# Rework of the prologue that prepares the first Mamba unit: its projection chunks rotate over four PSUM banks in a new order, with matching changes on the tensor and scalar engines

A Trainium2 kernel in raw Bass, reviewed for correctness before it was run.

## The reference

~~~python
import numpy as np
import jax
import jax.numpy as jnp
def _softmax(x, axis=-1):
    return jax.nn.softmax(x, axis=axis)
def _gelu(x):
    return jax.nn.gelu(x, approximate=True)
def _silu(x):
    return jax.nn.silu(x)
def _sigmoid(x):
    return jax.nn.sigmoid(x)
def _layernorm(x, axis=-1, eps=1e-05):
    m = jnp.mean(x, axis=axis, keepdims=True)
    v = jnp.var(x, axis=axis, keepdims=True)
    return (x - m) / jnp.sqrt(v + eps)
def _scatter_add(tgt, idx, src, axis=0):
    return tgt.at[idx].add(src)
def _segment_sum(src, seg, n):
    return jax.ops.segment_sum(src, seg, n)
kernel_name = 'mk_xattn_seq_d2_seqx_r4_ff131f'
def setup_inputs(seed: int=0):
    np.random.seed(seed)
    _w = jnp.asarray
    def _rec_inputs():
        import jax
        import jax.numpy as jnp
        _rk = jax.random.key(seed)
        x = -0.000929 + 1 * jax.random.normal(jax.random.fold_in(_rk, 1), (4, 512, 256), jnp.float32)
        _lenS = 512 - jax.random.randint(jax.random.fold_in(_rk, 7), (4,), 0, max(1, 512 // 4) + 1, jnp.int32)
        _lenS2 = 64 - jax.random.randint(jax.random.fold_in(_rk, 8), (4,), 0, max(1, 64 // 4) + 1, jnp.int32)
        _ctx_768P = jax.random.normal(jax.random.fold_in(_rk, 11), (4, 16, 192), jnp.float32)
        _ctx_768c = jax.random.dirichlet(jax.random.fold_in(_rk, 511), 0.3 * jnp.ones((16,), jnp.float32), (4, 64))
        _ctx_768t = jnp.einsum('bsk,bkd->bsd', _ctx_768c, _ctx_768P)
        _ctx_768t = _ctx_768t * jax.lax.rsqrt(jnp.mean(jnp.square(_ctx_768t)) + 1e-12) * 0.953939
        ctx_768 = -0.00286756 + 0.998052 * (_ctx_768t + 0.3 * jax.random.normal(jax.random.fold_in(_rk, 611), (4, 64, 192), jnp.float32))
        return (x, ctx_768)
    x, ctx_768 = _rec_inputs()
    def _L0_xattn_setup():
        import jax, jax.numpy as jnp
        import numpy as np
        B_, S_, P_, D_ = (2, 128, 64, 256)
        L_ = 4
        DI_ = 2 * D_
        DS_ = 16
        DC_ = 4
        DR_ = D_ // 16
        PCD_ = 192
        def rmsnorm(x, w, eps=1e-05):
            return x * jax.lax.rsqrt(jnp.mean(x * x, axis=-1, keepdims=True) + eps) * w
        def mamba_block(x, ip_w, cw, cb, xp_w, dtp_w, dtp_b, A_log, Dp, op_w):
            B, S, _ = x.shape
            xz = jnp.einsum('bsd,ed->bse', x, ip_w)
            xi, z = jnp.split(xz, 2, axis=-1)
            xt = xi.transpose(0, 2, 1)
            conv = jax.lax.conv_general_dilated(xt, cw[:, None, :], (1,), [(DC_ - 1, 0)], feature_group_count=DI_) + cb[:, None]
            xi = jax.nn.silu(conv.transpose(0, 2, 1))
            xdbl = jnp.einsum('bse,fe->bsf', xi, xp_w)
            dt, Bm, Cm = jnp.split(xdbl, [DR_, DR_ + DS_], axis=-1)
            dt = jax.nn.softplus(jnp.einsum('bsr,er->bse', dt, dtp_w) + dtp_b)
            A = -jnp.exp(A_log)
            dA = jnp.exp(dt[..., None] * A)
            dBu = dt[..., None] * Bm[:, :, None, :] * xi[..., None]
            def step(h, t):
                da, dbu, c = t
                h = da * h + dbu
                return (h, jnp.einsum('bes,bs->be', h, c))
            h0 = jnp.zeros((B, DI_, DS_), x.dtype)
            _, ys = jax.lax.scan(step, h0, (dA.transpose(1, 0, 2, 3), dBu.transpose(1, 0, 2, 3), Cm.transpose(1, 0, 2)))
            y = ys.transpose(1, 0, 2) + xi * Dp
            y = y * jax.nn.silu(z)
            return jnp.einsum('bse,de->bsd', y, op_w)
        key = jax.random.key(seed)
        ks = jax.random.split(key, 12)
        n = lambda k, s, sc=0.02: jax.random.normal(k, s, dtype=jnp.float32) * sc
        A_log = jnp.log(jnp.broadcast_to(jnp.arange(1, DS_ + 1, dtype=jnp.float32), (L_, DI_, DS_)))
        return {'x': jax.random.normal(ks[0], (B_, S_, D_), dtype=jnp.float32), 'prepend_cond': jax.random.normal(ks[1], (B_, P_, PCD_), dtype=jnp.float32), 'pre_w1': n(ks[2], (PCD_, D_)), 'pre_w2': n(ks[3], (D_, D_)), 'norm_w': jnp.ones((L_, D_), jnp.float32), 'in_proj_w': n(ks[4], (L_, 2 * DI_, D_)), 'conv_w': n(ks[5], (L_, DI_, DC_), 0.1), 'conv_b': jnp.zeros((L_, DI_), jnp.float32), 'x_proj_w': n(ks[6], (L_, DR_ + 2 * DS_, DI_)), 'dt_proj_w': n(ks[7], (L_, DI_, DR_), 0.1), 'dt_proj_b': jax.random.uniform(ks[8], (L_, DI_), jnp.float32, -4.0, -2.0), 'A_log': A_log, 'D_param': jnp.ones((L_, DI_), jnp.float32), 'out_proj_w': n(ks[9], (L_, D_, DI_)), 'final_norm_w': jnp.ones((D_,), jnp.float32)}
    _L0_xattn_all = _L0_xattn_setup()
    _L0_xattn_in = {k: v for k, v in _L0_xattn_all.items() if k in ('pre_w1', 'pre_w2', 'norm_w', 'in_proj_w', 'conv_w', 'conv_b', 'x_proj_w', 'dt_proj_w', 'dt_proj_b', 'A_log', 'D_param', 'out_proj_w', 'final_norm_w')}
    del _L0_xattn_all
    def _L1_xattn_setup():
        import jax, jax.numpy as jnp
        import numpy as np
        DIM1, DIM2, H = (256, 192, 16)
        HID = 4 * DIM1
        EPS = 1e-05
        def layernorm(x, w, b):
            mu = jnp.mean(x, axis=-1, keepdims=True)
            var = jnp.mean((x - mu) ** 2, axis=-1, keepdims=True)
            return (x - mu) * jax.lax.rsqrt(var + EPS) * w + b
        key = jax.random.key(seed)
        ks = jax.random.split(key, 12)
        s1 = 1.0 / np.sqrt(DIM1)
        s2 = 1.0 / np.sqrt(DIM2)
        sh = 1.0 / np.sqrt(HID)
        return {'x': jax.random.normal(ks[0], (4, 256, DIM1), jnp.float32), 'y': jax.random.normal(ks[1], (4, 256, DIM2), jnp.float32), 'ln1_w': jnp.ones((DIM1,), jnp.float32), 'ln1_b': jnp.zeros((DIM1,), jnp.float32), 'ln2_w': jnp.ones((DIM2,), jnp.float32), 'ln2_b': jnp.zeros((DIM2,), jnp.float32), 'ln3_w': jnp.ones((DIM1,), jnp.float32), 'ln3_b': jnp.zeros((DIM1,), jnp.float32), 'Wq': jax.random.uniform(ks[2], (DIM1, DIM1), jnp.float32, -s1, s1), 'Wkv': jax.random.uniform(ks[3], (DIM2, 2 * DIM1), jnp.float32, -s2, s2), 'Wproj': jax.random.uniform(ks[4], (DIM1, DIM1), jnp.float32, -s1, s1), 'bproj': jnp.zeros((DIM1,), jnp.float32), 'W1': jax.random.uniform(ks[5], (DIM1, HID), jnp.float32, -s1, s1), 'b1': jnp.zeros((HID,), jnp.float32), 'W2': jax.random.uniform(ks[6], (HID, DIM1), jnp.float32, -sh, sh), 'b2': jnp.zeros((DIM1,), jnp.float32)}
    _L1_xattn_all = _L1_xattn_setup()
    _L1_xattn_in = {k: v for k, v in _L1_xattn_all.items() if k in ('ln1_w', 'ln1_b', 'ln2_w', 'ln2_b', 'ln3_w', 'ln3_b', 'Wq', 'Wkv', 'Wproj', 'bproj', 'W1', 'b1', 'W2', 'b2')}
    del _L1_xattn_all
    return {'x': x, 'ctx_768': ctx_768, 'L0_xattn_pre_w1': _L0_xattn_in['pre_w1'], 'L0_xattn_pre_w2': _L0_xattn_in['pre_w2'], 'L0_xattn_norm_w': _L0_xattn_in['norm_w'], 'L0_xattn_in_proj_w': _L0_xattn_in['in_proj_w'], 'L0_xattn_conv_w': _L0_xattn_in['conv_w'], 'L0_xattn_conv_b': _L0_xattn_in['conv_b'], 'L0_xattn_x_proj_w': _L0_xattn_in['x_proj_w'], 'L0_xattn_dt_proj_w': _L0_xattn_in['dt_proj_w'], 'L0_xattn_dt_proj_b': _L0_xattn_in['dt_proj_b'], 'L0_xattn_A_log': _L0_xattn_in['A_log'], 'L0_xattn_D_param': _L0_xattn_in['D_param'], 'L0_xattn_out_proj_w': _L0_xattn_in['out_proj_w'], 'L0_xattn_final_norm_w': _L0_xattn_in['final_norm_w'], 'L1_xattn_ln1_w': _L1_xattn_in['ln1_w'], 'L1_xattn_ln1_b': _L1_xattn_in['ln1_b'], 'L1_xattn_ln2_w': _L1_xattn_in['ln2_w'], 'L1_xattn_ln2_b': _L1_xattn_in['ln2_b'], 'L1_xattn_ln3_w': _L1_xattn_in['ln3_w'], 'L1_xattn_ln3_b': _L1_xattn_in['ln3_b'], 'L1_xattn_Wq': _L1_xattn_in['Wq'], 'L1_xattn_Wkv': _L1_xattn_in['Wkv'], 'L1_xattn_Wproj': _L1_xattn_in['Wproj'], 'L1_xattn_bproj': _L1_xattn_in['bproj'], 'L1_xattn_W1': _L1_xattn_in['W1'], 'L1_xattn_b1': _L1_xattn_in['b1'], 'L1_xattn_W2': _L1_xattn_in['W2'], 'L1_xattn_b2': _L1_xattn_in['b2']}
def reference(x, ctx_768, L0_xattn_pre_w1, L0_xattn_pre_w2, L0_xattn_norm_w, L0_xattn_in_proj_w, L0_xattn_conv_w, L0_xattn_conv_b, L0_xattn_x_proj_w, L0_xattn_dt_proj_w, L0_xattn_dt_proj_b, L0_xattn_A_log, L0_xattn_D_param, L0_xattn_out_proj_w, L0_xattn_final_norm_w, L1_xattn_ln1_w, L1_xattn_ln1_b, L1_xattn_ln2_w, L1_xattn_ln2_b, L1_xattn_ln3_w, L1_xattn_ln3_b, L1_xattn_Wq, L1_xattn_Wkv, L1_xattn_Wproj, L1_xattn_bproj, L1_xattn_W1, L1_xattn_b1, L1_xattn_W2, L1_xattn_b2):
    import jax
    import jax.numpy as jnp
    def _L0_xattn_ref(x, prepend_cond, pre_w1, pre_w2, norm_w, in_proj_w, conv_w, conv_b, x_proj_w, dt_proj_w, dt_proj_b, A_log, D_param, out_proj_w, final_norm_w):
        import jax, jax.numpy as jnp
        import numpy as np
        B_, S_, P_, D_ = (2, 128, 64, 256)
        L_ = 4
        DI_ = 2 * D_
        DS_ = 16
        DC_ = 4
        DR_ = D_ // 16
        PCD_ = 192
        def rmsnorm(x, w, eps=1e-05):
            return x * jax.lax.rsqrt(jnp.mean(x * x, axis=-1, keepdims=True) + eps) * w
        def mamba_block(x, ip_w, cw, cb, xp_w, dtp_w, dtp_b, A_log, Dp, op_w):
            B, S, _ = x.shape
            xz = jnp.einsum('bsd,ed->bse', x, ip_w)
            xi, z = jnp.split(xz, 2, axis=-1)
            xt = xi.transpose(0, 2, 1)
            conv = jax.lax.conv_general_dilated(xt, cw[:, None, :], (1,), [(DC_ - 1, 0)], feature_group_count=DI_) + cb[:, None]
            xi = jax.nn.silu(conv.transpose(0, 2, 1))
            xdbl = jnp.einsum('bse,fe->bsf', xi, xp_w)
            dt, Bm, Cm = jnp.split(xdbl, [DR_, DR_ + DS_], axis=-1)
            dt = jax.nn.softplus(jnp.einsum('bsr,er->bse', dt, dtp_w) + dtp_b)
            A = -jnp.exp(A_log)
            dA = jnp.exp(dt[..., None] * A)
            dBu = dt[..., None] * Bm[:, :, None, :] * xi[..., None]
            def step(h, t):
                da, dbu, c = t
                h = da * h + dbu
                return (h, jnp.einsum('bes,bs->be', h, c))
            h0 = jnp.zeros((B, DI_, DS_), x.dtype)
            _, ys = jax.lax.scan(step, h0, (dA.transpose(1, 0, 2, 3), dBu.transpose(1, 0, 2, 3), Cm.transpose(1, 0, 2)))
            y = ys.transpose(1, 0, 2) + xi * Dp
            y = y * jax.nn.silu(z)
            return jnp.einsum('bse,de->bsd', y, op_w)
        p = jax.nn.silu(prepend_cond @ pre_w1) @ pre_w2
        h = jnp.concatenate([p, x], axis=1)
        for l in range(L_):
            h = h + mamba_block(rmsnorm(h, norm_w[l]), in_proj_w[l], conv_w[l], conv_b[l], x_proj_w[l], dt_proj_w[l], dt_proj_b[l], A_log[l], D_param[l], out_proj_w[l])
        h = rmsnorm(h, final_norm_w)
        return h[:, P_:, :]
    def _L1_xattn_ref(x, y, ln1_w, ln1_b, ln2_w, ln2_b, ln3_w, ln3_b, Wq, Wkv, Wproj, bproj, W1, b1, W2, b2):
        import jax, jax.numpy as jnp
        import numpy as np
        DIM1, DIM2, H = (256, 192, 16)
        HID = 4 * DIM1
        EPS = 1e-05
        def layernorm(x, w, b):
            mu = jnp.mean(x, axis=-1, keepdims=True)
            var = jnp.mean((x - mu) ** 2, axis=-1, keepdims=True)
            return (x - mu) * jax.lax.rsqrt(var + EPS) * w + b
        B, N1, C1 = x.shape
        hd = C1 // H
        scale = hd ** (-0.5)
        xn = layernorm(x, ln1_w, ln1_b)
        yn = layernorm(y, ln2_w, ln2_b)
        q = (xn @ Wq).reshape(B, N1, H, hd).transpose(0, 2, 1, 3)
        kv = (yn @ Wkv).reshape(B, y.shape[1], 2, H, hd)
        k = kv[:, :, 0].transpose(0, 2, 1, 3)
        v = kv[:, :, 1].transpose(0, 2, 1, 3)
        attn = jax.nn.softmax(jnp.einsum('bhqd,bhkd->bhqk', q, k) * scale, axis=-1)
        o = jnp.einsum('bhqk,bhkd->bhqd', attn, v).transpose(0, 2, 1, 3).reshape(B, N1, C1)
        x = x + (o @ Wproj + bproj)
        h = jax.nn.gelu(layernorm(x, ln3_w, ln3_b) @ W1 + b1, approximate=False)
        x = x + (h @ W2 + b2)
        return x
    x = _L0_xattn_ref(x, ctx_768, L0_xattn_pre_w1, L0_xattn_pre_w2, L0_xattn_norm_w, L0_xattn_in_proj_w, L0_xattn_conv_w, L0_xattn_conv_b, L0_xattn_x_proj_w, L0_xattn_dt_proj_w, L0_xattn_dt_proj_b, L0_xattn_A_log, L0_xattn_D_param, L0_xattn_out_proj_w, L0_xattn_final_norm_w)
    x = _L1_xattn_ref(x, ctx_768, L1_xattn_ln1_w, L1_xattn_ln1_b, L1_xattn_ln2_w, L1_xattn_ln2_b, L1_xattn_ln3_w, L1_xattn_ln3_b, L1_xattn_Wq, L1_xattn_Wkv, L1_xattn_Wproj, L1_xattn_bproj, L1_xattn_W1, L1_xattn_b1, L1_xattn_W2, L1_xattn_b2)
    return x
_drawn_inputs = setup_inputs
def setup_inputs(seed=0):
    import zlib
    import numpy as np
    out = dict(_drawn_inputs(seed))
    spreads = {'L0_xattn_norm_w': (1.0, 0.6),
     'L0_xattn_conv_b': (0.0, 0.8),
     'L0_xattn_D_param': (1.0, 0.6),
     'L0_xattn_final_norm_w': (1.0, 0.2),
     'L1_xattn_ln1_w': (1.0, 0.6),
     'L1_xattn_ln1_b': (0.0, 2.0),
     'L1_xattn_ln2_w': (1.0, 0.2),
     'L1_xattn_ln2_b': (0.0, 0.278),
     'L1_xattn_ln3_w': (1.0, 0.2),
     'L1_xattn_ln3_b': (0.0, 0.417),
     'L1_xattn_bproj': (0.0, 0.1),
     'L1_xattn_b1': (0.0, 0.1),
     'L1_xattn_b2': (0.0, 0.1)}
    factors = {'L0_xattn_pre_w1': 8.0,
     'L0_xattn_pre_w2': 8.0,
     'L0_xattn_in_proj_w': 5.808,
     'L0_xattn_conv_w': 8.0,
     'L0_xattn_x_proj_w': 8.0,
     'L0_xattn_dt_proj_w': 8.0,
     'L0_xattn_dt_proj_b': 8.0,
     'L0_xattn_A_log': 8.0,
     'L0_xattn_out_proj_w': 5.781}
    for name, (base, spread) in spreads.items():
        noise = np.random.default_rng([zlib.crc32(name.encode()), seed]).standard_normal(out[name].shape)
        drawn = base * np.exp(spread * noise) if base else spread * noise
        out[name] = jnp.asarray(drawn.astype(out[name].dtype))
    for name, factor in factors.items():
        out[name] = (out[name] * factor).astype(out[name].dtype)
    return out
~~~

## The kernel before

This version passed the check below.

Parts that the change does not touch are left out, as marked.

~~~python
from contextlib import ExitStack
import concourse.bass as bass
from concourse import mybir
F32 = mybir.dt.float32
BF16 = mybir.dt.bfloat16
U32 = mybir.dt.uint32
ALU = mybir.AluOpType
ACT = mybir.ActivationFunctionType
AX_X = mybir.AxisListType.X
P = 128
B = 4
S = 512
PRE = 64
T = PRE + S
HALF = T // 2
D = 256
KD = D // P
DC = 192
KC = 2
PC = DC // KC
DI = 2 * D
ET = DI // P
NS = 16
R = D // 16
NX = R + 2 * NS
TAPS = 4
L = 4
UNITS = L * B
W = ET * T
BANK = 512
EPS = 1e-5
SMALL = 2.0 ** -6
HEADS = 16
HD = D // HEADS
GH = 8
HID = 4 * D
KH = HID // P
LN_EXP = "natural_log_exp_and_others"
SLOTS = 4
def mamba_xattn_kernel(nc, xT, ctxT, pre_w1, pre_w2, norm_w, in_w, conv_w, conv_b, x_w, dt_w, dt_b,
                       a_log, d_skip, out_w, fin_w, ln1, ln2, ln3, wq, wkv, wproj, bproj, w1, b1, w2, b2,
                       outT):
    with ExitStack() as top:
        def sb(name, shape, dt=F32, ctx=top):
            return ctx.enter_context(nc.sbuf_tensor(name, shape, dt))
        def sem(name):
            return top.enter_context(nc.semaphore(name))
# ... lines 48 to 54 left out
def mamba_layers(nc, top, h, ones, ident, xT, ctxT, pre_w1, pre_w2, norm_w, in_w, conv_w, conv_b,
                 x_w, dt_w, dt_b, a_log, d_skip, out_w):
    with ExitStack() as ctx:
        def sb(name, shape, dt=F32):
            return ctx.enter_context(nc.sbuf_tensor(name, shape, dt))
        def psum(name, shape):
            return ctx.enter_context(nc.psum_tensor(name, shape, F32))
        def sem(name):
            return top.enter_context(nc.semaphore(name))
        w_in = sb("w_in", [P, KD, 2 * DI])
        w_out = sb("w_out", [P, ET, D])
        w_x = sb("w_x", [P, ET, NX])
        w_dt = sb("w_dt", [NX, DI])
        NPA = ET * TAPS + ET + ET + KD
        par_all = sb("par_all", [P, L, NPA])
# ... lines 70 to 78 left out
        sz = [sb(f"sz{p}", [P, ET, T]) for p in range(2)]
        dt = [sb(f"dt{p}", [P, ET, T]) for p in range(2)]
        u = [sb(f"u{p}", [P, ET, T]) for p in range(2)]
        bcs = [sb(f"bcs{p}", [3 * 2 * NS, T], BF16) for p in range(2)]
# ... lines 83 to 88 left out
        rstd = sb("rstd", [P, T])
        xdbl = rstd[0:NX, :]
        eps = sb("eps", [P, 1])
        carrier = sb("carrier", [P, 1])
# ... lines 93 to 102 left out
        p1 = flat1[:, 512:512 + KD * B * PRE].rearrange("p (k t) -> p k t", k=KD)
        y_ps = psum("y_ps", [P, 5 * BANK])
        bc_ps = psum("bc_ps", [P, 2, BANK])
        pj_ps = psum("pj_ps", [P, BANK])
        x_in = sem("x_in")
        pre_in = sem("pre_in")
# ... lines 109 to 136 left out
        dtx_ok = sem("dtx_ok")
        sp_act = sem("sp_act")
        sp_op = sem("sp_op")
        ser_op = sem("ser_op")
        u_ok = sem("u_ok")
        bc_mm = sem("bc_mm")
        b_ok = sem("b_ok")
        c_ok = sem("c_ok")
        dA_ok = sem("dA_ok")
        dbu_ok = sem("dbu_ok")
        scanned = sem("scanned")
        c_mul = sem("c_mul")
        y_mm = sem("y_mm")
        y_out = sem("y_out")
        y_skip = sem("y_skip")
        gated = sem("gated")
        op_mm = sem("op_mm")
        op_out = sem("op_out")
        res_ok = sem("res_ok")
        SP_ACT, SER, PART = 6, 10, 5
        PLAN = ((0, None, (0,)), (0, "ss", (0, 1)), (2, "xi", (0, 1, 2)), (3, "xi", (3, 4)), (4, "xi", (5,)), (4, "op", (0,)),
                (5, "xi", (6,)), (5, "op", (1,)), (6, "xi", (7,)), (6, "op", (2,)), (7, "z", (0,)), (7, "op", (3,)),
                (8, "z", (1, 2, 3)), (9, "z", (4, 5)), (9, "xp", (0,)), (10, "xp", (1,)), (10, "dt", (0, 1)),
                (11, "dt", (2, 3)), (11, "z", (6,)), (12, "dt", (4, 5)), (13, "z", (7,)), (13, "dt", (6, 7)))
        plan = [[(kind, c) if kind else None for at, kind, cs in PLAN if at == n for c in cs] for n in range(NS)]
        KINDS = {"ss": (ss_mm, ln_ms, 2), "xi": (xi_mm, xraw_ok, 2 * ET), "z": (z_mm, z_copied, 2 * ET),
                 "xp": (xp_mm, xdbl_ok, 2), "dt": (dt_mm, dtx_ok, 2 * ET), "op": (op_mm, op_out, 2 * KD)}
        DA_SLOT = [n % 3 for n in range(NS - 1)] + [1]
        DA_PREV = [max(m for m in range(-NS, n) if DA_SLOT[m % NS] == DA_SLOT[n]) for n in range(NS)]
        DECAYS = [(1,), (2, 3)] + [(n + 2,) for n in range(2, NS - 2)] + [(), (NS,)]
        CONVS = (3, 4, 6, 7)
        LAG = 2
        hs = lambda half: slice(HALF * half, HALF * half + HALF)
        def chunks(i, ahead):
            has_op = not (isinstance(i, int) and i < 1)
            return [[m if m and (has_op if m[0] == "op" else ahead) else None for m in step] for step in plan]
        def of_unit(i, m):
            return i - 1 if m[0] == "op" else i + 1
        def made(i, m):
            return KINDS[m[0]][0], KINDS[m[0]][2] * of_unit(i, m) + m[1] + 1
        def emptied(i, m):
            return KINDS[m[0]][1], KINDS[m[0]][2] * of_unit(i, m) + m[1] + 1
        def over_units(eng, unit):
            unit(0, 0, True)
            with eng.Fori(0, (UNITS - 2) // 2) as j:
                unit(2 * j + 1, 1, True)
                unit(2 * j + 2, 0, True)
            unit(UNITS - 1, (UNITS - 1) % 2, False)
        block = ctx.enter_context(nc.Block())
        @block.sync
        def _(sp):
            sp.dma_start(cT, ctxT.rearrange("(k p) t -> p k t", p=PC)).then_inc(pre_in, 16)
            sp.dma_start(pw1, pre_w1.rearrange("(k p) d -> p k d", p=PC)).then_inc(pre_in, 16)
            sp.dma_start(pw2, pre_w2.rearrange("(k p) d -> p k d", p=P)).then_inc(pre_in, 16)
            o = 0
            for src, n in ((conv_w, ET * TAPS), (conv_b, ET), (dt_b, ET), (norm_w, KD)):
                sp.dma_start(par_all[:, :, o:o + n], src.rearrange("p (l e) -> p l e", l=L)).then_inc(par_in, 16)
                o += n
            sp.dma_start(h[:, 0, :, PRE:T], xT[0:P].rearrange("p (b t) -> p b t", b=B)).then_inc(x_in, 16)
            sp.dma_start(h[:, 1, :, PRE:T], xT[P:D].rearrange("p (b t) -> p b t", b=B)).then_inc(x_in, 16)
            def load_a(l):
                sp.dma_start(w_in[:], in_w[l].rearrange("(k p) e -> p k e", p=P)).then_inc(wA_in, 16)
                sp.dma_start(w_x[:], x_w[l].rearrange("(k p) e -> p k e", p=P)).then_inc(wA_in, 16)
                sp.dma_start(w_dt[2 * NS:NX, :], dt_w[l]).then_inc(wA_in, 16)
            def load_o(l):
                sp.dma_start(w_out[:], out_w[l].rearrange("(k p) e -> p k e", p=P)).then_inc(wO_in, 16)
# ... lines 203 to 213 left out
        def _(pool):
# ... lines 215 to 224 left out
            def gate(m, p):
                pool.wait_ge(y_skip, m + 1)
                pool.wait_ge(sz_ok, m + 1)
                nc.gpsimd.tensor_tensor(xc[p][:], dt[p][:], sz[p][:], ALU.mult).then_inc(gated, 1)
            def residual(m, p):
                pool.wait_ge(op_out, 2 * KD * (m + 1))
                t = h[:, :, m % B, :]
                nc.gpsimd.tensor_tensor(t, t, dt[p][:, 0:KD, :], ALU.add).then_inc(res_ok, 1)
            def scaled_input(k, p, g):
                e = slice(2 * g, 2 * g + 2)
                pool.wait_ge(sp_op, 2 * k + g + 1)
                nc.gpsimd.tensor_tensor(u[p][:, e, :], dt[p][:, e, :], xc[p][:, e, :],
                                        ALU.mult).then_inc(u_ok, 1)
            def unit(i, p, ahead):
                q = 1 - p
                before = not (isinstance(i, int) and i == 0)
                for n in range(NS):
                    s = n % SLOTS
                    if ahead and n in (14, 15):
                        scaled_input(i + 1, q, n - 14)
                    pool.wait_ge(c_ok, NS * i + n + 1)
                    pool.wait_ge(scanned, NS * i + n + 1)
                    nc.gpsimd.tensor_tensor(st[s][:], st[s][:], Cs[s][:].unsqueeze(1).broadcast_to([P, ET, T]),
                                            ALU.mult).then_inc(c_mul, 1)
                    if before and n == 3:
                        gate(i - 1, q)
                    if before and n == 9:
                        residual(i - 1, q)
            scaled_input(0, 0, 0)
            scaled_input(0, 0, 1)
            over_units(pool, unit)
            last = UNITS - 1
            gate(last, last % 2)
            residual(last, last % 2)
        @block.tensor
        def _(pe):
            def chunk(i, q, m, before):
                kind, c = m
                half, et = c % 2, c // 2
                o = pj_ps[:, 0:HALF]
                if before:
                    pe.wait_ge(*emptied(*before))
                if kind == "ss":
                    if c == 0:
                        pe.wait_ge(squares, i + 2)
                    pairs = [(ones[:], sq[:, kd, hs(half)]) for kd in range(KD)]
                elif kind in ("xi", "z"):
                    if m == ("xi", 0):
                        pe.wait_ge(xn_ok, i + 2)
                        pe.wait_ge(wA_in, 48 * ((i + 1) // B + 1))
                    col = (et + (ET if kind == "z" else 0)) * P
                    pairs = [(w_in[:, kd, col:col + P], xn[:, kd, hs(half)]) for kd in range(KD)]
                elif kind == "xp":
                    if c == 0:
                        pe.wait_ge(xc_ok, i + 2)
                    o = pj_ps[0:NX, 0:HALF]
                    pairs = [(w_x[:, e, :], xc[q][:, e, hs(half)]) for e in range(ET)]
                elif kind == "dt":
                    pairs = [(w_dt[2 * NS:NX, et * P:et * P + P], xdbl[2 * NS:NX, hs(half)])]
                elif kind == "op":
                    if c == 0:
                        pe.wait_ge(gated, i)
                        pe.wait_ge(wO_in, 16 * ((i - 1) // B + 1))
                    pairs = [(w_out[:, e, et * P:et * P + P], xc[q][:, e, hs(half)]) for e in range(ET)]
                for n, (lhsT, rhs) in enumerate(pairs):
                    mm = nc.tensor.matmul(o, lhsT, rhs, start=n == 0, stop=n == len(pairs) - 1)
                mm.then_inc(KINDS[kind][0], 1)
            def with_before(i, ahead):
                before = (i - 1, ("dt", 2 * ET - 1)) if not (isinstance(i, int) and i < 0) else None
                out = []
                for step in chunks(i, ahead):
                    out.append([])
                    for m in step:
                        out[-1].append(m and (m, before))
                        before = (i, m) if m else before
                return out
            def spread(i, p, n, which):
                if which == 0:
                    if n == 0:
                        pe.wait_ge(part_op, PART * (i + 1))
                    if not (isinstance(i, int) and i == 0 and n == 0):
                        pe.wait_ge(c_ok, NS * i + n)
                else:
                    pe.wait_ge(b_ok, NS * i + n + 1)
                row = which * NS + n
                for half in range(2):
                    mm = nc.tensor.matmul(bc_ps[:, half, 0:HALF], pick[:, row:row + 1].broadcast_to([96, P]),
                                          bcs[p][:, hs(half)], start=True, stop=True)
                mm.then_inc(bc_mm, 1)
            def state_sum(i, n, cs):
                if n == 0 and 0 in cs:
                    if not (isinstance(i, int) and i == 0):
                        pe.wait_ge(y_out, i)
                if 0 in cs:
                    pe.wait_ge(c_mul, NS * i + n + 1)
                s = st[n % SLOTS][:].rearrange("p e t -> p (e t)")
                for c in cs:
                    lo, hi = c * BANK, min(W, (c + 1) * BANK)
                    mm = nc.tensor.matmul(y_ps[:, lo:hi], ident[:], s[:, lo:hi], start=n == 0, stop=n == NS - 1)
                if 4 in cs:
                    mm.then_inc(y_mm, 1)
            def unit(i, p, ahead):
                q = 1 - p
                steps = with_before(i, ahead)
                for n in range(NS):
                    todo = [(lambda m=m: chunk(i, q, *m)) if m else (lambda: None) for m in steps[n]]
                    todo += [lambda: None] * (3 - len(todo))
                    go = n < NS - 1 or ahead
                    nxt = (i, p, n + 1) if n < NS - 1 else (i + 1, q, 0)
                    old = (i, n - LAG) if n >= LAG else (i - 1, n - LAG + NS)
                    have = n >= LAG or not (isinstance(i, int) and i == 0)
                    todo[0]()
                    if go:
                        spread(*nxt, 1)
                    if have:
                        state_sum(*old, (0, 1, 2))
                    todo[1]()
                    if have:
                        state_sum(*old, (3, 4))
                    if n < NS - 2 or ahead:
                        spread(*((i, p, n + 2) if n < NS - 2 else (i + 1, q, n + 2 - NS)), 0)
                    todo[2]()
            pe.wait_ge(pre_in, 48)
            for m in range(KD):
                for k in range(KC):
                    mm = nc.tensor.matmul(y_ps[:, m * BANK:m * BANK + B * PRE], pw1[:, k, m * P:m * P + P],
                                          cT[:, k, :], start=k == 0, stop=k == KC - 1)
                mm.then_inc(pre_mm, 1)
            pe.wait_ge(pre_act, KD)
            for m in range(KD):
                for k in range(KD):
                    mm = nc.tensor.matmul(y_ps[:, (2 + m) * BANK:(2 + m) * BANK + B * PRE],
                                          pw2[:, k, m * P:m * P + P], p1[:, k, :],
                                          start=k == 0, stop=k == KD - 1)
                mm.then_inc(pre_mm, 1)
            pe.wait_ge(zeroed, 5)
            pe.wait_ge(consts, 6)
            for step in with_before(-1, True):
                for m in step:
                    if m:
                        chunk(-1, 0, *m)
            spread(0, 0, 0, 0)
            spread(0, 0, 0, 1)
            spread(0, 0, 1, 0)
            over_units(pe, unit)
            for n in range(NS - LAG, NS):
                state_sum(UNITS - 1, n, range(5))
            for c in range(2 * KD):
                chunk(UNITS, (UNITS - 1) % 2, ("op", c),
                      (UNITS, ("op", c - 1)) if c else (UNITS - 1, ("op", 2 * KD - 1)))
        @block.scalar
        def _(act):
            def take_chunk(i, q, m):
                kind, c = m
                half, et = c % 2, c // 2
                k = i + 1
                src = pj_ps[:, 0:HALF]
                func, bias = ACT.Copy, 0.0
                act.wait_ge(*made(i, m))
                if kind == "ss":
                    if c == 0 and not (isinstance(k, int) and k == 0):
                        act.wait_ge(xn_ok, k)
                    dst, func, bias = rstd[:, hs(half)], ACT.Ln, eps[:, 0:1]
                elif kind == "xi":
                    dst = xraw[et][:, hs(half)]
                elif kind == "z":
                    if c == 0 and not (isinstance(k, int) and k < 2):
                        act.wait_ge(gated, k - 1)
                    dst = sz[q][:, et, hs(half)]
                elif kind == "xp":
                    if c == 0 and not (isinstance(k, int) and k == 0):
                        act.wait_ge(part_op, PART * k)
                        act.wait_ge(dt_mm, 2 * ET * k)
                    src, dst = pj_ps[0:NX, 0:HALF], xdbl[:, hs(half)]
                elif kind == "dt":
                    if c == 0:
                        act.wait_ge(xc_ok, k + 1)
                    dst, func, bias = u[q][:, et, hs(half)], ACT.Identity, dtb(et)
                elif kind == "op":
                    dst = dt[q][:, et, hs(half)]
                nc.scalar.activation(dst, src, func, bias=bias).then_inc(KINDS[kind][1], 1)
            def take_y(m, p):
                act.wait_ge(y_mm, NS * (m + 1))
                act.wait_ge(dA_ok, NS * (m + 1))
                nc.scalar.activation(dt[p][:].rearrange("p e t -> p (e t)"), y_ps[:, 0:W],
                                     ACT.Copy).then_inc(y_out, 1)
            def square(k, bsel):
                if not (isinstance(k, int) and k < 2):
                    act.wait_ge(scanned, NS * (k - 2) + 6)
                if not (isinstance(k, int) and k == 0):
                    act.wait_ge(sp_op, 2 * k)
                nc.scalar.activation(sq, h[:, :, bsel, :], ACT.Square).then_inc(squares, 1)
            def finish_rstd(k):
                act.wait_ge(ln_ms, 2 * k + 2)
                nc.scalar.activation(rstd[:], rstd[:], ACT.Exp, scale=-0.5).then_inc(rstd_ok, 1)
            def silu_z(k, p):
                act.wait_ge(z_copied, 2 * ET * k + 2 * ET)
                nc.scalar.activation(sz[p][:], sz[p][:], ACT.Silu).then_inc(sz_ok, 1)
                nc.scalar.preload_act_table_set(LN_EXP)
            def silu_xc(k, p):
                act.wait_ge(conv_op, TAPS * ET * (k + 1))
                if not (isinstance(k, int) and k < 2):
                    act.wait_ge(op_mm, 2 * KD * (k - 1))
                nc.scalar.activation(xc[p][:], u[p][:], ACT.Silu).then_inc(xc_ok, 1)
                nc.scalar.preload_act_table_set(LN_EXP)
            def softplus(k, p, g):
                e = slice(2 * g, 2 * g + 2)
                act.wait_ge(dtx_ok, 2 * ET * k + ET * (g + 1))
                if g == 1:
                    act.wait_ge(z_mm, 2 * ET * (k + 1))
                else:
                    if not (isinstance(k, int) and k < 2):
                        act.wait_ge(res_ok, k - 1)
                nc.scalar.activation(wexp[:, e, :], u[p][:, e, :], ACT.Abs).then_inc(sp_act, 1)
                act.wait_ge(sp_act, SP_ACT * k + 3 * g + 1)
                nc.scalar.activation(wexp[:, e, :], wexp[:, e, :], ACT.Exp, scale=-1.0).then_inc(sp_act, 1)
                act.wait_ge(sp_act, SP_ACT * k + 3 * g + 2)
                nc.scalar.activation(dt[p][:, e, :], wexp[:, e, :], ACT.Ln, bias=1.0).then_inc(sp_act, 1)
            def decay(i, p, n, ets):
                if 0 in ets:
                    if n == 0:
                        act.wait_ge(sp_op, 2 * (i + 1))
                        if not (isinstance(i, int) and i == 0):
                            act.wait_ge(dA_ok, NS * i)
                        layer = i // B
                        nc.scalar.activation(nega[:], nega_all[:, layer, :], ACT.Copy).then_inc(nega_cur, 1)
                        act.wait_ge(nega_cur, i + 1)
                    if not (isinstance(i, int) and i == 0 and DA_PREV[n] < 0):
                        act.wait_ge(scanned, NS * i + DA_PREV[n] + 1)
                for et in ets:
                    a = nc.scalar.activation(dA[DA_SLOT[n]][:, et, 1:T], dt[p][:, et, 1:T], ACT.Exp,
                                             scale=nega[:, et * NS + n:et * NS + n + 1])
                if ET - 1 in ets:
                    a.then_inc(dA_ok, 1)
            def take_row(i, n, which):
                act.wait_ge(bc_mm, 2 * (NS * i + n) + which + 1)
                if which == 0:
                    if not (isinstance(i, int) and i == 0 and n < 2):
                        act.wait_ge(dbu_ok, NS * i + n - 1)
                    dst, ok = Bs[n % 2], b_ok
                else:
                    if not (isinstance(i, int) and i == 0 and n < SLOTS):
                        act.wait_ge(c_mul, NS * i + n - SLOTS + 1)
                    dst, ok = Cs[n % SLOTS], c_ok
                nc.scalar.activation(dst[:].rearrange("p (a c) -> p a c", a=2), bc_ps[:, :, 0:HALF],
                                     ACT.Copy).then_inc(ok, 1)
            def after_step(k, p, n):
                if n == 0:
                    finish_rstd(k)
                elif n == 8:
                    silu_xc(k, p)
                elif n == 11:
                    softplus(k, p, 0)
                elif n == 13:
                    softplus(k, p, 1)
                elif n == 14:
                    silu_z(k, p)
            def unit(i, p, ahead):
                q = 1 - p
                steps = chunks(i, ahead)
                for n in range(NS):
                    nxt = (i, p, n + 1) if n < NS - 1 else (i + 1, q, 0)
                    go = n < NS - 1 or ahead
                    if n == 0 and ahead:
                        square(i + 1, (i + 1) % B)
                    todo = [(lambda m=m: take_chunk(i, q, m)) if m else (lambda: None) for m in steps[n]]
                    todo += [lambda: None] * (3 - len(todo))
                    if n == LAG and not (isinstance(i, int) and i == 0):
                        take_y(i - 1, q)
                    ahd = [(i, p, m) if m < NS else (i + 1, q, 0) for m in DECAYS[n] if m < NS or ahead]
                    for m in ahd[:1]:
                        decay(*m, (0,))
                    todo[0]()
                    if go:
                        take_row(nxt[0], nxt[2], 1)
                    for m in ahd[:1]:
                        decay(*m, (1, 2))
                    todo[1]()
                    for m in ahd[:1]:
                        decay(*m, (3,))
                    if n < NS - 2 or ahead:
                        take_row(*((i, n + 2) if n < NS - 2 else (i + 1, n + 2 - NS)), 0)
                    todo[2]()
                    for m in ahd[1:]:
                        decay(*m, range(ET))
                    if ahead:
                        after_step(i + 1, q, n)
            for m in range(KD):
                act.wait_ge(pre_mm, m + 1)
                nc.scalar.activation(p1[:, m, :], y_ps[:, m * BANK:m * BANK + B * PRE],
                                     ACT.Silu).then_inc(pre_act, 1)
            nc.scalar.preload_act_table_set(LN_EXP)
            act.wait_ge(par_in, 96)
            nc.scalar.activation(nega_all[:], nega_all[:], ACT.Exp).then_inc(a_exp, 1)
            act.wait_ge(h_pre, KD)
            act.wait_ge(x_in, 32)
            act.wait_ge(zeroed, 5)
            square(0, 0)
            for n, step in enumerate(chunks(-1, True)):
                for m in step:
                    if m:
                        take_chunk(-1, 0, m)
                after_step(0, 0, n)
            act.wait_ge(a_neg, 1)
            take_row(0, 0, 0)
            decay(0, 0, 0, (0, 1, 2, 3))
            take_row(0, 0, 1)
            take_row(0, 1, 0)
            over_units(act, unit)
            take_y(UNITS - 1, (UNITS - 1) % 2)
            for c in range(2 * KD):
                take_chunk(UNITS, (UNITS - 1) % 2, ("op", c))
        @block.vector
        def _(dve):
            def copy_params(k):
                if not (isinstance(k, int) and k == 0):
                    dve.wait_ge(dtx_ok, 2 * ET * k)
                nc.vector.tensor_copy(par[:], par_all[:, k // B, :]).then_inc(par_cur, 1)
                dve.wait_ge(par_cur, k + 1)
            def norm(k):
                dve.wait_ge(rstd_ok, k + 1)
                for kd in range(KD):
                    a = nc.vector.scalar_tensor_tensor(out=xn[:, kd, :], in0=h[:, kd, k % B, :], scalar=nw(kd),
                                                       in1=rstd[:], op0=ALU.mult, op1=ALU.mult)
                a.then_inc(xn_ok, 1)
            def skip(m, p):
                dve.wait_ge(y_out, m + 1)
                for et in range(ET):
                    a = nc.vector.scalar_tensor_tensor(out=dt[p][:, et, :], in0=xc[p][:, et, :],
                                                       scalar=dskip[:, m // B, et:et + 1],
                                                       in1=dt[p][:, et, :], op0=ALU.mult, op1=ALU.add)
                a.then_inc(y_skip, 1)
            def conv(k, p, et):
                if et == 0 and not (isinstance(k, int) and k < 2):
                    dve.wait_ge(dbu_ok, NS * (k - 1))
                dve.wait_ge(xraw_ok, 2 * (ET * k + et) + 2)
# ... lines 561 to 569 left out
            def split(k, p):
                n = 2 * NS
                dve.wait_ge(xdbl_ok, 2 * k + 2)
                if not (isinstance(k, int) and k < 2):
                    dve.wait_ge(c_ok, NS * (k - 1))
                part = [bcs[p][n * j:n * j + n, :] for j in range(3)]
                src = xdbl[0:n, :]
                for j in range(3):
                    nc.vector.tensor_copy(part[j], src).then_inc(part_op, 1)
                    dve.wait_ge(part_op, PART * k + 2 * j + 1)
                    if j < 2:
                        nc.vector.tensor_tensor(rest, src, part[j], ALU.subtract).then_inc(part_op, 1)
                        dve.wait_ge(part_op, PART * k + 2 * j + 2)
                        src = rest
            def softplus(k, p, g, ops):
                e = slice(2 * g, 2 * g + 2)
                w, s, l, x = wexp[:, e, :], ser[:, e, :], dt[p][:, e, :], u[p][:, e, :]
                if 0 in ops:
                    dve.wait_ge(sp_act, SP_ACT * k + 3 * g + 3)
# ... lines 589 to 596 left out
                if 3 in ops:
                    dve.wait_ge(ser_op, SER * k + 5 * g + 3)
                    nc.vector.tensor_scalar(w, w, SMALL, None, ALU.is_lt).then_inc(ser_op, 1)
                if 4 in ops:
                    dve.wait_ge(ser_op, SER * k + 5 * g + 4)
# ... lines 602 to 607 left out
            def unit(i, p, ahead):
                q = 1 - p
                first = isinstance(i, int) and i == 0
                for n in range(NS):
                    s = n % SLOTS
                    dve.wait_ge(b_ok, NS * i + n + 1)
                    if n == 0:
                        dve.wait_ge(u_ok, 2 * (i + 1))
                    if not (first and n < SLOTS):
                        dve.wait_ge(y_mm, NS * i + n - SLOTS + 1)
                    nc.vector.tensor_tensor(st[s][:], u[p][:], Bs[n % 2][:].unsqueeze(1).broadcast_to([P, ET, T]),
# ... lines 619 to 625 left out
                    nc.vector.tensor_tensor_scan(f, dA[DA_SLOT[n]][:].rearrange("p e t -> p (e t)"), f, 0.0,
                                                 ALU.mult, ALU.add).then_inc(scanned, 1)
                    if n == 2 and not first:
                        skip(i - 1, q)
                    if ahead:
                        if n == 1:
                            norm(i + 1)
                        if n in CONVS:
                            conv(i + 1, q, CONVS.index(n))
                        if n == 11:
                            split(i + 1, q)
                        for g, ops in {13: ((0, range(6)),),
                                       14: ((1, range(6)),)}.get(n, ()):
                            softplus(i + 1, q, g, ops)
            nc.vector.memset(ones[:], 1.0 / D).then_inc(zeroed, 1)
            nc.vector.memset(dA[0][:, :, 0:1], 0.0).then_inc(zeroed, 1)
# ... lines 642 to 645 left out
            for m in range(KD):
                dve.wait_ge(pre_mm, KD + m + 1)
                nc.vector.tensor_copy(h[:, m, :, 0:PRE],
                                      y_ps[:, (2 + m) * BANK:(2 + m) * BANK + B * PRE].rearrange(
                                          "p (b t) -> p b t", b=B)).then_inc(h_pre, 1)
            dve.wait_ge(a_exp, 1)
            nc.vector.tensor_scalar(nega_all[:], nega_all[:], -1.0, None, ALU.mult).then_inc(a_neg, 1)
            dve.wait_ge(par_in, 96)
            dve.wait_ge(x_in, 32)
# ... lines 655 to 663 left out
def attention_block(nc, top, h, ones, ident, ctxT, fin_w, ln1, ln2, ln3, wq, wkv, wproj, bproj,
                    w1, b1, w2, b2, outT):
    with ExitStack() as ctx:
        def sb(name, shape, dt=F32):
            return ctx.enter_context(nc.sbuf_tensor(name, shape, dt))
        def psum(name, shape):
            return ctx.enter_context(nc.psum_tensor(name, shape, F32))
        def sem(name):
            return top.enter_context(nc.semaphore(name))
        CT = B * PRE
        QT = S // P
        G = D // P
        PAIRS = HEADS // 2
        PG = GH // 2
        SCALE = HD ** -0.5
# ... lines 679 to 750 left out
        USES = ([("ms", "act"), ("mean1", "dve"), ("var1", "act")] + [(f"q{m}", "act") for m in range(G)]
                + [(f"o{g}", "act") for g in range(G)] + [(f"p{m}", "dve") for m in range(KD)]
                + [("mean3", "dve"), ("var3", "act"), ("pad", None)])
        MLP = KH + KD
        NAMES = [u for u, _ in USES]
        N_USES = len(USES) - 1
        N_ACT = sum(e == "act" for _, e in USES)
        N_DVE = sum(e == "dve" for _, e in USES)
# ... lines 759 to 764 left out
        def taken(b, use):
# ... lines 766 to 768 left out
            return (by_act, N_ACT * b + n) if who == "act" else (by_dve, N_DVE * b + n)
        def before(use):
            at = NAMES.index(use) - 2
            ago = 0 if at >= 0 else 1
# ... lines 773 to 780 left out
        def _(sp):
# ... lines 782 to 784 left out
            for t, src in ((fin_s, fin_w), (ln1_s, ln1), (ln3_s, ln3), (bp_s, bproj), (b1_s, b1), (b2_s, b2)):
                sp.dma_start(t[:], src).then_inc(w_in, 16)
            for t, src, ok in ((wq_s, wq, w_in), (wp_s, wproj, w_in), (w1_s, w1, mlp_w_in), (w2_s, w2, mlp_w_in)):
                sp.dma_start(t[:], src.rearrange("(k p) e -> p k e", p=P)).then_inc(ok, 16)
            with sp.Fori(0, B) as b:
                for kd in range(KD):
# ... lines 791 to 826 left out
        def _(pe):
# ... lines 828 to 887 left out
            def result(m, j):
                pe.wait_ge(mlp_out, MLP * m + KH + j - 1)
                for k in range(KH):
                    if j == 0 and k in (0, KH // 2):
                        pe.wait_ge(gelu_ok, 2 * m + (1 if k == 0 else 2))
                    mm = nc.tensor.matmul(mj[j % 2][:], w2_s[:, k, j * P:j * P + P], hT[:, k, :],
                                          start=k == 0, stop=k == KH - 1)
# ... lines 895 to 942 left out
        def _(act):
            def rstd(b, use, nth):
# ... lines 945 to 948 left out
                nc.scalar.activation(rs[:], rs[:], ACT.Exp, scale=-0.5).then_inc(rs_ok, 1)
            def shift(b, nth, ln, dst):
                act.wait_ge(xh_ok, 3 * b + nth)
                for k in range(KD):
# ... lines 953 to 958 left out
            act.wait_ge(c_mm, 2)
            nc.scalar.activation(crs[:], pj[1][0:PC, 0:CT], ACT.Ln, bias=eps[0:PC, 0:1]).then_inc(c_act, 1)
            act.wait_ge(c_act, 2)
            nc.scalar.activation(crs[:], crs[:], ACT.Exp, scale=-0.5).then_inc(c_act, 1)
# ... lines 963 to 966 left out
            for g in range(G):
                act.wait_ge(c_mm, 3 + g)
                nc.scalar.activation(kT[:, g, :], pj[g][:, 0:CT], ACT.Copy).then_inc(kv_out, 1)
            for b in range(B):
                for odd in range(2):
                    act.wait_ge(c_mm, 2 + G + 2 * b + odd + 1)
                    rows = slice(odd * PRE, odd * PRE + PRE)
                    nc.scalar.activation(vdup[rows, b, :], v_ps(b)[rows], ACT.Copy).then_inc(kv_out, 1)
            act.wait_ge(w_in, 128)
            def gelu(m):
                half = KH // 2
                for n in range(2):
                    act.wait_ge(mlp_out, MLP * m + half * (n + 1))
                    e = hT[:, half * n:half * n + half, :]
                    nc.scalar.activation(e, e, ACT.Gelu).then_inc(gelu_ok, 1)
# ... lines 982 to 1017 left out
        def _(dve):
# ... lines 1019 to 1030 left out
            dve.wait_ge(w_in, 128)
            def scale(b, nth, src, dst, w):
                dve.wait_ge(rs_ok, 3 * b + nth + 1)
                for k in range(KD):
                    a = nc.vector.scalar_tensor_tensor(out=dst(k), in0=src(k), scalar=w[:, k:k + 1], in1=rs[:],
                                                       op0=ALU.mult, op1=ALU.mult)
                return a
            def centre(b, use, src):
                dve.wait_ge(pj_mm, filled(b, use))
                m = bank(use)[:].unsqueeze(1).broadcast_to([P, KD, S])
                nc.vector.tensor_tensor(xm[:], src[:], m, ALU.subtract).then_inc(by_dve, 1)
            def hidden_out(m, *js):
                for j in js:
# ... lines 1044 to 1106 left out
def kernel(**a):
# ... lines 1108 to 1138 left out
    args = {n: nc.dram_tensor(n + "_dram", v.shape, mybir.dt.from_np(v.dtype), kind="ExternalInput").ap()
            for n, v in arrays.items()}
    outT = nc.dram_tensor("outT_dram", (KD, B, P, S), F32, kind="ExternalOutput").ap()
# ... lines 1142 to 1146 left out
~~~

## The change

Before the first unit runs, nothing overlaps its projections, and one shared bank `pj_ps` made every chunk wait until the previous one was emptied. The change lists these 28 chunks in `FIRST` and rotates them over four banks of `y_ps`, which is idle until the first state sum. The tensor engine can then run up to four chunks ahead of the scalar engine. The scalar engine empties the chunks in the same order, with the rstd, SiLU and softplus steps placed between them and `silu_z(0, 0)` moved off the path to the first scan.

~~~diff
--- before.py
+++ after.py
@@ -157,8 +157,11 @@
         PLAN = ((0, None, (0,)), (0, "ss", (0, 1)), (2, "xi", (0, 1, 2)), (3, "xi", (3, 4)), (4, "xi", (5,)), (4, "op", (0,)),
                 (5, "xi", (6,)), (5, "op", (1,)), (6, "xi", (7,)), (6, "op", (2,)), (7, "z", (0,)), (7, "op", (3,)),
                 (8, "z", (1, 2, 3)), (9, "z", (4, 5)), (9, "xp", (0,)), (10, "xp", (1,)), (10, "dt", (0, 1)),
                 (11, "dt", (2, 3)), (11, "z", (6,)), (12, "dt", (4, 5)), (13, "z", (7,)), (13, "dt", (6, 7)))
+        FIRST = [(kind, c) for kind, n in (("ss", 2), ("xi", 2 * ET), ("z", 2 * ET), ("xp", 2), ("dt", 2 * ET))
+                 for c in range(n)]
+        AHEAD_BANKS = 4
         plan = [[(kind, c) if kind else None for at, kind, cs in PLAN if at == n for c in cs] for n in range(NS)]
         KINDS = {"ss": (ss_mm, ln_ms, 2), "xi": (xi_mm, xraw_ok, 2 * ET), "z": (z_mm, z_copied, 2 * ET),
                  "xp": (xp_mm, xdbl_ok, 2), "dt": (dt_mm, dtx_ok, 2 * ET), "op": (op_mm, op_out, 2 * KD)}
         DA_SLOT = [n % 3 for n in range(NS - 1)] + [1]
@@ -169,8 +172,14 @@
         hs = lambda half: slice(HALF * half, HALF * half + HALF)
         def chunks(i, ahead):
             has_op = not (isinstance(i, int) and i < 1)
             return [[m if m and (has_op if m[0] == "op" else ahead) else None for m in step] for step in plan]
+        def pj(i, m):
+            rows = NX if m[0] == "xp" else P
+            if isinstance(i, int) and i < 0:
+                lo = FIRST.index(m) % AHEAD_BANKS * BANK
+                return y_ps[0:rows, lo:lo + HALF]
+            return pj_ps[0:rows, 0:HALF]
         def of_unit(i, m):
             return i - 1 if m[0] == "op" else i + 1
         def made(i, m):
             return KINDS[m[0]][0], KINDS[m[0]][2] * of_unit(i, m) + m[1] + 1
@@ -260,9 +269,9 @@
         def _(pe):
             def chunk(i, q, m, before):
                 kind, c = m
                 half, et = c % 2, c // 2
-                o = pj_ps[:, 0:HALF]
+                o = pj(i, m)
                 if before:
                     pe.wait_ge(*emptied(*before))
                 if kind == "ss":
                     if c == 0:
@@ -276,9 +285,8 @@
                     pairs = [(w_in[:, kd, col:col + P], xn[:, kd, hs(half)]) for kd in range(KD)]
                 elif kind == "xp":
                     if c == 0:
                         pe.wait_ge(xc_ok, i + 2)
-                    o = pj_ps[0:NX, 0:HALF]
                     pairs = [(w_x[:, e, :], xc[q][:, e, hs(half)]) for e in range(ET)]
                 elif kind == "dt":
                     pairs = [(w_dt[2 * NS:NX, et * P:et * P + P], xdbl[2 * NS:NX, hs(half)])]
                 elif kind == "op":
@@ -289,9 +297,9 @@
                 for n, (lhsT, rhs) in enumerate(pairs):
                     mm = nc.tensor.matmul(o, lhsT, rhs, start=n == 0, stop=n == len(pairs) - 1)
                 mm.then_inc(KINDS[kind][0], 1)
             def with_before(i, ahead):
-                before = (i - 1, ("dt", 2 * ET - 1)) if not (isinstance(i, int) and i < 0) else None
+                before = (i - 1, ("dt", 2 * ET - 1))
                 out = []
                 for step in chunks(i, ahead):
                     out.append([])
                     for m in step:
@@ -358,12 +366,10 @@
                                           start=k == 0, stop=k == KD - 1)
                 mm.then_inc(pre_mm, 1)
             pe.wait_ge(zeroed, 5)
             pe.wait_ge(consts, 6)
-            for step in with_before(-1, True):
-                for m in step:
-                    if m:
-                        chunk(-1, 0, *m)
+            for n, m in enumerate(FIRST):
+                chunk(-1, 0, m, (-1, FIRST[n - AHEAD_BANKS]) if n >= AHEAD_BANKS else None)
             spread(0, 0, 0, 0)
             spread(0, 0, 0, 1)
             spread(0, 0, 1, 0)
             over_units(pe, unit)
@@ -377,9 +383,9 @@
             def take_chunk(i, q, m):
                 kind, c = m
                 half, et = c % 2, c // 2
                 k = i + 1
-                src = pj_ps[:, 0:HALF]
+                src = pj(i, m)
                 func, bias = ACT.Copy, 0.0
                 act.wait_ge(*made(i, m))
                 if kind == "ss":
                     if c == 0 and not (isinstance(k, int) and k == 0):
@@ -394,9 +400,9 @@
                 elif kind == "xp":
                     if c == 0 and not (isinstance(k, int) and k == 0):
                         act.wait_ge(part_op, PART * k)
                         act.wait_ge(dt_mm, 2 * ET * k)
-                    src, dst = pj_ps[0:NX, 0:HALF], xdbl[:, hs(half)]
+                    dst = xdbl[:, hs(half)]
                 elif kind == "dt":
                     if c == 0:
                         act.wait_ge(xc_ok, k + 1)
                     dst, func, bias = u[q][:, et, hs(half)], ACT.Identity, dtb(et)
@@ -519,18 +525,23 @@
             act.wait_ge(h_pre, KD)
             act.wait_ge(x_in, 32)
             act.wait_ge(zeroed, 5)
             square(0, 0)
-            for n, step in enumerate(chunks(-1, True)):
-                for m in step:
-                    if m:
-                        take_chunk(-1, 0, m)
-                after_step(0, 0, n)
+            for m in FIRST:
+                if m == ("xi", 0):
+                    finish_rstd(0)
+                elif m == ("xp", 0):
+                    silu_xc(0, 0)
+                elif m == ("dt", 4):
+                    softplus(0, 0, 0)
+                take_chunk(-1, 0, m)
+            softplus(0, 0, 1)
             act.wait_ge(a_neg, 1)
             take_row(0, 0, 0)
             decay(0, 0, 0, (0, 1, 2, 3))
             take_row(0, 0, 1)
             take_row(0, 1, 0)
+            silu_z(0, 0)
             over_units(act, unit)
             take_y(UNITS - 1, (UNITS - 1) % 2)
             for c in range(2 * KD):
                 take_chunk(UNITS, (UNITS - 1) % 2, ("op", c))
~~~

## The check

The check is the build for the chip, then a run in the instruction-level simulator with its race detector on. The run must end, and the outputs must be finite and agree with the reference within bounds. The ways it can end:

A. it passes
B. a data race: two accesses to the same memory (SBUF, PSUM or DRAM) that nothing orders, a PSUM bank conflict among them
C. a semaphore race: a wait that different increments can meet, or an increment or clear that is not ordered with a wait and can change what the wait sees
D. deadlock or hang: instructions wait on each other for ever, whether the build finds the cycle, the simulator stops, or the run times out
E. NaN or inf turns up in an output or on the way
F. wrong values: finite, but they differ from the reference by more than the check allows
G. a read of memory that was never written or still holds another tile's data, or an access out of bounds
H. the build refuses the kernel: no space, an operand or instruction that the hardware rules do not allow, or a check of the builder such as low-precision accumulation
I. the chip stops the program with an error

## The review, before the run

**Order of the new stream.** `FIRST` gives ss at indices 0–1, xi at 2–9, z at 10–17, xp at 18–19 and dt at 20–27. Both engines walk this order, so each `made` count matches: for i = -1, `of_unit` is 0 and chunk c waits for c + 1.

**PSUM banks.** Chunk n uses bank n % 4 and waits for `emptied` of chunk n - 4, the last user of that bank. This closes reuse within the stream.
- Banks 0 and 1 held the `pw1` products; PE waits `pre_act` 2 before going on.
- Banks 2 and 3 are read by the DVE copies into `h`. ACT waits `h_pre` before `square(0, 0)`, and ss 0 waits `squares` 1, so those reads come first.
- dt 4–7 leave banks 0–3 last. The first `state_sum` waits `c_mul` 1, which follows `c_ok` 1, which ACT issues after every `take_chunk`. Safe.
- Unit 0's ss 0 still waits `dtx_ok` 8 before using `pj_ps`. Harmless.
- PE and ACT may work at once, but in different banks.

**What the old wait also ordered.** With one bank, `before` was always the chunk just ahead, so it guarded SBUF operands as well as the bank. Each kind's operands need checking now.
- ss reads `sq`: explicit `squares` wait.
- xi and z read `xn`: explicit `xn_ok` and `wA_in` waits at xi 0.
- xp reads `xc`: explicit `xc_ok` wait at xp 0.
- dt reads `xdbl[2 * NS:NX, hs(half)]`: the branch has only `pairs = ...` and no wait. ACT writes `xdbl` in `take_chunk` of xp 0 and xp 1, incrementing `xdbl_ok`.

In the old plan dt 0 followed xp 1, so its `before` wait was `xdbl_ok` >= 2. Now:
- dt 0 is n = 20, and `FIRST[16]` is z 6: it waits `z_copied` >= 7.
- dt 1 is n = 21, and `FIRST[17]` is z 7: it waits `z_copied` >= 8.
- dt 2 waits `xdbl_ok` >= 1 and reads half 0; dt 3 waits `xdbl_ok` >= 2 and reads half 1. Both are covered.

ACT reaches those `z_copied` values before it even starts `silu_xc(0, 0)`. The only other wait nearby is xp 0's `xc_ok` 1, which also precedes the `xdbl` copies. No chain leads from the copy of xp 0 to dt 0's read, or from the copy of xp 1 to dt 1's read. PE may issue dt 1 straight after xp 1 while ACT is still emptying xp 1. These are unordered SBUF accesses by two engines. `xdbl` aliases `rstd[0:NX, :]`, so an early read gets old rstd values: written and finite, but wrong. The skill page "The Big Picture" says engines run in parallel and synchronise only through semaphores, so program order on PE gives no help.

**Other ACT changes.**
- `finish_rstd(0)` before xi 0: `ln_ms` 2 is already reached, and DVE `norm(0)` feeds PE's `xn_ok` wait. No cycle.
- `silu_xc(0, 0)` before xp 0: all eight xi copies are done, so the convolutions can finish.
- ACT overwriting `rstd` as `xdbl` follows `conv_op`, hence DVE's `norm(0)`, assuming the hidden DVE prologue keeps norm before conv.
- `softplus(0, 0, 0)` before dt 4 needs `dtx_ok` 4, already reached; group 1 needs 8, reached after the loop. z matmuls are finished by then.
- `silu_z(0, 0)` later: `sz[0]` is first used by `gate(0, 0)`, which waits `sz_ok` 1. It reloads the LN/EXP table set afterwards.

**Shapes and steady state.** `pj` gives 48 rows for xp and 128 otherwise, 288 columns within a 512-column bank. Units from 0 on still use `pj_ps` with chained waits, so xp 1 still guards dt 0 there.

The least trustworthy place is the wait passed for dt 0 and dt 1 by `FIRST[n - AHEAD_BANKS]`. Stale values could surface as F only if the detector missed this.

A 4%, B 89%, C 1%, D 1%, E 1%, F 2%, G 1%, H 1%, I 0%.

Forecast: B

## The result

The version failed with a data race.

~~~text
RaceCondition: Single-core race (core 0)
WRITE(rstd) without proper synchronization with prior op READ(rstd) which is PE instruction #53, but this WRITE is only synchronized with PE instructions through #48.
Prior Instruction I-543 :  PE Matmult wait:S[z_copied]>=7 out=[dt.float32@y_ps_set:[[2560, 128], [1, 288]]] in=[dt.float32@rstd_set+18432:[[576, 16], [1, 288]], dt.float32@w_dt_set+16384:[[512, 16], [1, 128]]] start_tensor_calc=True stop_tensor_calc=True tile_size=(32, 128) tile_position=(32, 0)  update:S[dt_mm]++1
Current Instruction I-1922 : ACT Activation wait:S[xp_mm]>=1 out=[dt.float32@rstd_set:[[576, 48], [1, 288]]] in=[dt.float32@y_ps_set+1024:[[2560, 48], [1, 288]], 0, 1, 0] func=ActivationFunctionType.Copy  update:S[xdbl_ok]++1
~~~

## The repair

A later version passed the same check. Against the failing version:

~~~diff
--- before.py
+++ after.py
@@ -282,18 +282,20 @@
                         pe.wait_ge(xn_ok, i + 2)
                         pe.wait_ge(wA_in, 48 * ((i + 1) // B + 1))
                     col = (et + (ET if kind == "z" else 0)) * P
                     pairs = [(w_in[:, kd, col:col + P], xn[:, kd, hs(half)]) for kd in range(KD)]
                 elif kind == "xp":
                     if c == 0:
                         pe.wait_ge(xc_ok, i + 2)
                     pairs = [(w_x[:, e, :], xc[q][:, e, hs(half)]) for e in range(ET)]
                 elif kind == "dt":
+                    if c == 0:
+                        pe.wait_ge(xdbl_ok, 2 * (i + 2))
                     pairs = [(w_dt[2 * NS:NX, et * P:et * P + P], xdbl[2 * NS:NX, hs(half)])]
                 elif kind == "op":
                     if c == 0:
                         pe.wait_ge(gated, i)
                         pe.wait_ge(wO_in, 16 * ((i - 1) // B + 1))
                     pairs = [(w_out[:, e, et * P:et * P + P], xc[q][:, e, hs(half)]) for e in range(ET)]
                 for n, (lhsT, rhs) in enumerate(pairs):
                     mm = nc.tensor.matmul(o, lhsT, rhs, start=n == 0, stop=n == len(pairs) - 1)
                 mm.then_inc(KINDS[kind][0], 1)
~~~

## Why

**The fault.** The change rotates the unit-0 chunks over four banks and passes each chunk from the fifth on a new wait: `chunk(-1, 0, m, (-1, FIRST[n - AHEAD_BANKS]) if n >= AHEAD_BANKS else None)`. That wait shows that the chunk four places back has been emptied, so the PSUM bank is free; it shows nothing about the chunks after that one. In the failing version, the `dt` branch of `chunk` has no wait of its own, only `pairs = [(w_dt[2 * NS:NX, et * P:et * P + P], xdbl[2 * NS:NX, hs(half)])]`. Its operand `xdbl` is written by ACT when it empties the xp chunks.

Before the change, `before` named the chunk directly ahead. For dt 0 that is xp 1, so PE waited for `xdbl_ok` 2. This wait, written for the shared bank, also ordered the SBUF operand.

**The message, by numbers.** In `FIRST`, xp 0 is index 18, xp 1 is 19 and dt 0 is 20. The chunk four back from dt 0 is index 16, z 6, whose `emptied` value is 7. This is the printed `wait:S[z_copied]>=7`. Bank 20 % 4 = 0 matches the output at `y_ps_set` offset 0. The writer reads bank 18 % 4 = 2, column 1024, and waits `xp_mm` 1, so it is the copy of xp 0.

The PE numbers agree if matmuls are counted from 1. The prologue issues 8 for `pre_w1` and `pre_w2`, 4 for ss, 16 for xi and 16 for z, which makes 44. Then xp 0 is 45–48, xp 1 is 49–52 and dt 0 is 53. The copy waits for xp 0 only, hence "through #48", and the read is "#53".

The overlap is plain. dt 0 starts at element 18432 = 32 × 576, so it reads partitions 32–47, columns 0–287. The copy writes partitions 0–47 of the same columns. The tensor is `rstd` because `xdbl = rstd[0:NX, :]`.

Events run as follows. PE meets `xc_ok` 1, then issues xp 0, xp 1 and dt 0, since `z_copied` 7 was reached earlier. ACT then writes the xp 0 result over bytes already read. The intended dependency is write, then read. It is reported as a write after an unordered read because the read came first.

**The repair.** The two added lines, `if c == 0:` and `pe.wait_ge(xdbl_ok, 2 * (i + 2))`, remove the fault. For i = -1 the value is 2, reached only after both xp copies. PE waits there before dt 0, and every later dt chunk follows it on PE, so dt 1 is covered too. dt 1 needed it: its bank wait was `z_copied` 8, from index 17, while it reads the half that xp 1 fills. dt 2 and dt 3 already waited for `xdbl_ok` 1 and 2 through indices 18 and 19.

This is a cure, since it orders the read after the data it needs. It adds no cycle: both xp chunks stand ahead of it on PE, and for unit 0 ACT's copies have no wait of their own but the one on `xp_mm`. For units i ≥ 0 the value equals the chained wait on xp 1, so the lines add no ordering there. The bank rotation, the new ACT order and the moved `silu_z(0, 0)` stay as they were, and the repaired version passes with them.

**Not settled.** The message names only dt 0. That dt 1 is likewise unordered with the copy of xp 1 follows from the code; whether the tool would have flagged it was not run. How far the outputs would have been off was not measured.

## On a chip

It could do harm on a chip: the page "The Big Picture" calls unsynchronised access by parallel engines a real hazard. By the code, dt 0 or dt 1 could read old `rstd` values in place of the xp result, giving finite but wrong step sizes for the first channel tile of unit 0. No chip run is shown.

## The review in hindsight

The review was right in letter and cause. The deciding step was to ask what the old wait ordered besides the bank: "With one bank, `before` was always the chunk just ahead, so it guarded SBUF operands as well as the bank." It then took each chunk kind, looked for an explicit operand wait, and found none for `dt`.

The index arithmetic made the case firm. It gave dt 0 as n = 20 and its wait as `z_copied` >= 7, which is the wait the tool prints on the prior instruction. The alias of `xdbl` with `rstd` was also named.

One emphasis differs from the run. The sentence on timing describes dt 1 against the copy of xp 1, while the tool stopped at dt 0 against the copy of xp 0. The review had listed both pairs as unordered, so the finding is not affected, though its "straight after xp 1" is loose: dt 0 stands between xp 1 and dt 1 in `FIRST`.

## What to carry to other kernels

When a chain of waits on one shared buffer is loosened to a rotation over several, list everything the old chain ordered, not only the buffer. For each consumer, find the wait that covers every operand it reads. Here the bank wait had also ordered an SBUF operand, and going from one bank to four moved that wait to a chunk issued before the operand's producer. An explicit wait on the producer's semaphore, at the count reached after the last write that the consumer reads, keeps that read after its write whatever the rotation depth; later overwrites of the operand need their own check.
